# Three-layer graph network with mean aggregation, GRU update and edge attention

A Trainium2 kernel in raw Bass, and a series of changes to it. Each change is traced through the code, then its result is given.

The kernel is written with one instruction stream per engine inside an `nc.Block()`, and every order between streams comes from explicit semaphores. The attention layer needs one row of source logits per edge, held in `al3` by column of 128 edges. The first `ONEHOT_COLS` columns come from one-hot matmuls: SP loads `lows`, PE spreads them into PSUM, ACT and DVE turn them into `low_hots`, PE picks the logits, and DVE multiplies by `highs` and reduces, in `IT3` rounds of eight groups. The remaining columns are fetched by Pool's indirect DMAs through the rings `idx_stage` and `stage3`, which ACT fills and empties in quarters counted by `staged3`, `gathered3` and `all_logits`. DVE then adds the start logits in `aj`, takes a running maximum along each row, and ACT applies the exponential.

## The kernel

This version passes the check below. Parts that the changes do not touch are left out, as marked.

~~~python
from contextlib import ExitStack
import concourse.bass as bass
from concourse import mybir
from concourse.alu_op_type import AluOpType as ALU
ACT = mybir.ActivationFunctionType
F32 = mybir.dt.float32
BF16 = mybir.dt.bfloat16
I32 = mybir.dt.int32
AX = mybir.AxisListType.X
DVE_ENGINE = mybir.EngineType.DVE
def ceil_div(a, b):
    return -(-a // b)
def build(nc, x, src, dst, edge_type, edge_weight, mean_w, mean_b, msg_w, msg_b, embed, w_ih, w_hh,
          b_ih, b_hh, att_w, att, out):
    P = 128
    NODES, D = x.shape
    (EDGES,) = src.shape
    BLOCKS = ceil_div(NODES, P)
    LAST = NODES - (BLOCKS - 1) * P
    NPAD = BLOCKS * P
    CHUNKS = ceil_div(EDGES, P)
    EPAD = CHUNKS * P
    TAIL = EPAD - EDGES
    RING = 16
    HALF = RING // 2
    ITERS = ceil_div(CHUNKS + BLOCKS - 1, RING)
    STEPS = ITERS * RING
    CT = ceil_div(CHUNKS, P)
    CREST = CHUNKS - (CT - 1) * P
    KT = ceil_div(STEPS, P)
    KW = KT * P
    TYPES = embed.shape[0]
    ROW = D + TYPES
    NOBODY = 1 << 20
    EPS = 1e-5
    HEADS = att.shape[1]
    C = att.shape[2] // 2
    HA = 2 * HEADS
    ROW3 = D + HA
    BIG = 1.0e38
    IT3 = 35
    COLS3 = 2 * RING
    ONEHOT_COLS = IT3 * COLS3
    GATHER_COLS = CHUNKS - ONEHOT_COLS
    ROUNDS3 = ceil_div(GATHER_COLS, RING)
    TAIL3 = GATHER_COLS - (ROUNDS3 - 1) * RING
    G3 = 4
    GROUPS3 = COLS3 // G3
    LOWS = 2 * P
    HIGHS = ceil_div(BLOCKS, 2)
    HM = HEADS * HIGHS
    LNG = 6
    NLN = ceil_div(BLOCKS, LNG)
    COPIES = 8
    MROW = D + 1
    Q = 4
    GROUPS = STEPS // Q
    PIECE = LNG // 2
    PIECES = ceil_div(BLOCKS, PIECE)
    OUTSIDE = 200.0
    QW = 256
    NQ = ceil_div(NPAD, QW)
    NATT = ceil_div(BLOCKS, 3)
    FINAL = 7
    FB = BLOCKS // FINAL
    WL = 16 * (11 + 2 * HEADS)
    assert D == P and BLOCKS % FINAL == 0 and KT == CT and ROUNDS3 < IT3 and TAIL3 > 0
    ctx = ExitStack()
    with ctx:
        def sb(name, shape, dt=F32):
            return ctx.enter_context(nc.sbuf_tensor(name, shape, dt))
        def sem(name):
            return ctx.enter_context(nc.semaphore(name))
        def dram(name, shape, dt=F32):
            return nc.dram_tensor(name, shape, dt).ap()
# ... lines 76 to 86 left out
        X = sb("X", [P, BLOCKS, D])
# ... lines 88 to 91 left out
        H = sb("H", [P, BLOCKS, D])
# ... lines 93 to 114 left out
        pb = sb("pb", [P, CT])
        adv = sb("adv", [P, CT])
        adv_sum = sb("adv_sum", [P, CT])
        one13 = sb("one13", [P, BLOCKS])
        start_step = sb("start_step", [P, CT])
        pad_start = sb("pad_start", [P, 1])
        vw = sb("vw", [P, CT, 2], BF16)
        chunk_idx = sb("chunk_idx", [P, KT], I32)
        blk = sb("blk", [P, KT])
        neg_base = sb("neg_base", [P, KT])
        brow = sb("brow", [1, KW])
        off_row = sb("off_row", [1, KW], I32)
        stats = sb("stats", [P, BLOCKS, 6])
# ... lines 128 to 169 left out
        PS = ctx.enter_context(nc.psum_tensor("PS", [P, 8, 512], F32))
# ... lines 171 to 244 left out
        logits_written = sem("logits_written")
        starts_written = sem("starts_written")
        last_loaded = sem("last_loaded")
        first_back = sem("first_back")
        filled_back = sem("filled_back")
        staged3 = sem("staged3")
        gathered3 = [sem(f"gathered3_{q}") for q in range(RING // G3)]
        ring_cleared = sem("ring_cleared")
        src3_loaded = sem("src3_loaded")
        low_made = sem("low_made")
        low_turned = sem("low_turned")
        low_ready = sem("low_ready")
        low_stored = sem("low_stored")
# ... lines 258 to 294 left out
        AN = CHUNKS * HEADS
# ... lines 296 to 299 left out
        taken = [0]
        def part_of_msg(columns):
            taken[0] += columns
            return msg[:, taken[0] - columns:taken[0]]
        products = part_of_msg(2 * B3 * HM).rearrange("p (n s m) -> p n s m", n=2, m=HM)
        highs = part_of_msg(2 * B3 * HIGHS).rearrange("p (n s b) -> p n s b", n=2, b=HIGHS)
        apart = part_of_msg(2 * G3 * P).bitcast(BF16).rearrange("p (n k) -> p n k", n=4)
        low_hots = [part_of_msg(2 * G3 * P).bitcast(BF16).rearrange("p (n k) -> p n k", n=4) for v in range(2)]
        lows = type_step[0:1, 0:B3 * P].bitcast(BF16).rearrange("p (n s e) -> p n s e", n=2, e=P)
        parts3 = part_of_msg(3 * HM).bitcast(BF16).rearrange("p (a v m) -> p a v m", a=3, v=2)
        left3 = products[:, 0, 0:2, :]
        spread_bank = (0, 1, 6, 7)
        ones_row = flat_ring[0:1, KW:KW + P // 2].bitcast(BF16)
        dstT = onehot[:, 0:2 * Q, :]
        same = onehot[:, 2 * Q:4 * Q, :]
# ... lines 315 to 328 left out
        h_flat = H[:, :, :].rearrange("p b f -> p (b f)")
        def slot(u, w):
            return PS[:, u // 2, (u % 2) * 256:(u % 2) * 256 + w]
        block = ctx.enter_context(nc.Block())
        @block.sync
        def _(sp):
            sp.wait_ge(consts_set, 1)
            for n, (full, pad, tail) in enumerate(((dst_pad, dst, pad_i), (src_pad, src, pad_z), (type_pad, edge_type, pad_z),
                                                   (weight_pad, edge_weight, pad_f))):
                sp.dma_start(full[0:EDGES].rearrange("(a b) -> a b", a=16), pad.rearrange("(a b) -> a b", a=16)
                             ).then_inc(copied, 16)
                sp.dma_start(full[EDGES:EPAD].rearrange("(a b) -> a b", a=1), tail[:, :]).then_inc(copied, 16)
                if n == 0:
                    sp.wait_ge(ring_cleared, 1)
                    sp.dma_start(raw3[0:P - 1, 0:CHUNKS], src[0:(P - 1) * CHUNKS].rearrange("(p j) -> p j", p=P - 1)
                                 ).then_inc(src3_loaded, 16)
                    sp.dma_start(raw3[P - 1:P, 0:CHUNKS - TAIL], src[(P - 1) * CHUNKS:EDGES].rearrange("(p j) -> p j", p=1)
                                 ).then_inc(src3_loaded, 16)
            whole = (BLOCKS - 1) * P
            sp.dma_start(X[:, 0:BLOCKS - 1, :], x[0:whole, :].rearrange("(b p) f -> p b f", p=P)).then_inc(x_loaded, 16)
            sp.dma_start(X[0:LAST, BLOCKS - 1, :], x[whole:NODES, :]).then_inc(x_loaded, 16)
            sp.dma_start(w_mean[:, :, :], mean_w.rearrange("(a f) o -> f a o", a=2)).then_inc(w_loaded, 16)
            sp.dma_start(b_mean[:, :], mean_b.rearrange("(a o) -> a o", a=1).broadcast_to([P, D])
                         ).then_inc(w_loaded, 16)
# ... lines 353 to 363 left out
            def write_table(n, norm, groups):
                for g in groups:
                    sp.wait_ge(ln_relu, NLN * norm + g + 1)
                    b0, b1 = g * LNG, min(BLOCKS, (g + 1) * LNG)
                    sp.dma_start(tables[n][b0 * P:b1 * P, :].rearrange("(b p) f -> p b f", p=P),
                                 H[:, b0:b1, :]).then_inc(table_written, 16)
# ... lines 370 to 392 left out
            def load_rows3(i, q):
                sp.dma_start(rows3[:, q * Q:(q + 1) * Q, :],
                             edge_rows[bass.ds(i * RING + q * Q, Q), :, :].rearrange("k a e -> a k e")
                             ).then_inc(rows3_loaded[q], 16)
# ... lines 397 to 404 left out
            AHEAD = 6
# ... lines 406 to 418 left out
            sp.wait_ge(staged, 2 * ITERS * 2)
            sp.dma_start(dst3, dst_pad.rearrange("(p j) -> p j", p=P)).then_inc(last_loaded, 16)
            sp.dma_start(prev3[1:P, :], dst_pad[CHUNKS - 1:EPAD - 1].rearrange("(p j) -> p j", p=P - 1)
                         ).then_inc(last_loaded, 16)
            sp.dma_start(prev3[0:1, 1:CHUNKS], dst_pad[0:CHUNKS - 1].rearrange("(p j) -> p j", p=1)
                         ).then_inc(last_loaded, 16)
            with nc.allow_non_contiguous_dma("the first destination of each row"):
                sp.dma_start(first3[:, :], dst_pad.rearrange("(p j) -> p j", p=P)[:, 0:1]).then_inc(last_loaded, 16)
            sp.dma_start(src3[:, 0:CHUNKS], src_pad.rearrange("(p j) -> p j", p=P)).then_inc(last_loaded, 16)
            sp.wait_ge(att_stored, NATT)
            sp.dma_start(logit_table.rearrange("(b p) h -> p b h", p=P), HWv[:, :, D:ROW3]).then_inc(logits_written, 16)
            def load_lows(i, m):
                sp.dma_start(lows[:, m % 2, :, :], low_rows[bass.ds(i * COLS3 + m * 2 * G3, 2 * G3), :].unsqueeze(0)
                             ).then_inc(lows_loaded[m % 2], 16)
            def low_round(i, first):
                for m in range(first, COLS3 // (2 * G3)):
                    sp.wait_ge(low_spread, i * GROUPS3 + 2 * (m - 1))
                    load_lows(i, m)
            for m in range(2):
                load_lows(0, m)
            low_round(0, 2)
            with sp.Fori(1, IT3) as i:
                low_round(i, 0)
            sp.wait_ge(starts_written, 16 * BLOCKS)
            sp.dma_start(aj, start_logits.rearrange("(p j) h -> p (j h)", p=P)).then_inc(filled_back, 16)
            sp.wait_ge(sums_ready, 1)
            sp.dma_start(sums_dram.rearrange("(p j) h -> p (j h)", p=P), mx).then_inc(sums_written, 16)
            for n in range(FINAL):
                sp.wait_ge(out_ready, n + 1)
                b0, b1 = n * FB, min(BLOCKS - 1, (n + 1) * FB)
                sp.dma_start(out[b0 * P:b1 * P, :].rearrange("(b p) f -> p b f", p=P), X[:, b0:b1, :]).then_inc(out_written, 16)
            sp.dma_start(out[whole:NODES, :], X[0:LAST, BLOCKS - 1, :]).then_inc(out_written, 16)
            sp.wait_ge(out_written, 16 * (FINAL + 1))
        @block.gpsimd
        def _(pool):
# ... lines 454 to 456 left out
            pool.memset(X[:, BLOCKS - 1, :], 0.0)
            pool.memset(pad_f[:, :], 0.0).then_inc(consts_set, 1)
            pool.iota(iota_k[:, :], pattern=[[1, KW]], base=0, channel_multiplier=0,
                      allow_small_or_imprecise_dtypes=True)
# ... lines 461 to 466 left out
            with nc.allow_non_contiguous_dma("one number of each chunk"):
                for full, at, off in ((first_dst, 0, 0), (prev_dst, 1, P - 1)):
                    body, tail = P * P, (CT - 1) * P * P
                    pool.dma_start(full[at:P, 0:1], dst[off:off + (P - at) * P].rearrange("(p e) -> p e", e=P)[:, 0:1]
                                   ).then_inc(ends_loaded, 16)
                    lead = off - at * P
                    pool.dma_start(full[:, 1:CT - 1], dst[body + lead:tail + lead].rearrange("(t p e) -> p t e", p=P, e=P)[:, :, 0]
                                   ).then_inc(ends_loaded, 16)
                    pool.dma_start(full[0:CREST - 1, CT - 1:CT],
                                   dst[tail + lead:tail + lead + (CREST - 1) * P].rearrange("(p e) -> p e", e=P)[:, 0:1]
                                   ).then_inc(ends_loaded, 16)
                    z = tail + lead + (CREST - 1) * P
                    pool.dma_start(full[CREST - 1:CREST, CT - 1:CT], dst[z:z + 1].rearrange("(p e) -> p e", p=1)
                                   ).then_inc(ends_loaded, 16)
            pool.wait_ge(copied, 128)
            pool.wait_ge(chunks_known, 1)
            def gather_rows(n, pad):
                view = pad.rearrange("(c e) -> c e", e=P)
                dest = rows[n] if n == 3 else rows_i[n]
                for t in range(KT):
                    pool.indirect_dma_start(dest[:, t * P:(t + 1) * P], None, view,
                                            bass.IndirectOffsetOnAxis(ap=chunk_idx[:, t:t + 1], axis=0)
                                            ).then_inc(rows_gathered[n], 16)
# ... lines 490 to 505 left out
            def scatter(q):
                for s in range(Q):
                    u = q * Q + s
                    pool.indirect_dma_start(back[u % COPIES], bass.IndirectOffsetOnAxis(ap=idx_stage[:, u:u + 1], axis=0),
                                            sums_out[:, u % COPIES, :], None, compute_op=ALU.add
                                            ).then_inc(scattered[u % COPIES], 16)
# ... lines 512 to 523 left out
                                        ).then_inc(starts_written, 16)
            pool.wait_ge(logits_written, 16)
            pool.wait_ge(last_loaded, 80)
            pool.indirect_dma_start(first_logits[:, :], None, logit_table,
                                    bass.IndirectOffsetOnAxis(ap=first3[:, 0:1], axis=0)).then_inc(first_back, 16)
            def gather_round(i, columns):
                for q in range(ceil_div(columns, G3)):
                    pool.wait_ge(staged3, i * (RING // G3) + (q + 1))
                    pool.sem_inc(pool_passed, 1)
                    for u in range(q * G3, min(columns, (q + 1) * G3)):
                        pool.indirect_dma_start(stage3[:, u, :], None, logit_table,
                                                bass.IndirectOffsetOnAxis(ap=idx_stage[:, u:u + 1], axis=0)
                                                ).then_inc(gathered3[q], 16)
            with pool.Fori(0, ROUNDS3 - 1) as i:
                gather_round(i, RING)
            gather_round(ROUNDS3 - 1, TAIL3)
            pool.wait_ge(sums_written, 16)
            for b in range(BLOCKS):
                pool.indirect_dma_start(sumsN[:, b, :], None, sums_dram,
                                        bass.IndirectOffsetOnAxis(ap=end_i[:, b:b + 1], axis=0),
                                        bounds_check=EPAD - 1, oob_is_err=False).then_inc(sums_back[b // FB], 16)
        @block.scalar
        def _(act):
            def deviations(n, g):
                b0, b1 = g * LNG, min(BLOCKS, (g + 1) * LNG)
                act.wait_ge(ln_var, NLN * n + g + 1)
                act.activation(sd[:, b0:b1], ve[:, b0:b1], ACT.Sqrt).then_inc(ln_sd, 1)
            def normalize(n, g):
                act.wait_ge(ln_scale, NLN * n + g + 1)
                if g == 0 and n in (1, 3):
                    act.wait_ge(table_written, 16 * NLN * (1 if n == 1 else 2))
                for b in range(g * LNG, min(BLOCKS, (g + 1) * LNG)):
                    ins = act.activation(H[:, b, :], X[:, b, :], ACT.Relu, bias=nmr[:, b:b + 1], scale=rstd[:, b:b + 1])
                ins.then_inc(ln_relu, 1)
            def layer_norm(n):
                deviations(n, 0)
                for g in range(NLN):
                    if g < NLN - 1:
                        deviations(n, g + 1)
                    normalize(n, g)
            def store_h(n):
                for q in range(ceil_div(BLOCKS, 4)):
                    w = min(4, BLOCKS - 4 * q) * P
                    act.wait_ge(h_turned, ceil_div(BLOCKS, 4) * (n - 1) + q + 1)
                    act.activation(hT[:, q * 512:q * 512 + w], PS[:, q % 8, 0:w], ACT.Copy).then_inc(h_stored, 1)
            def edge_stages(turn):
                def stage(i, h):
                    act.activation(idx_stage[:, h * HALF:(h + 1) * HALF], src_idx[:, bass.ds(i * RING + h * HALF, HALF)],
                                   ACT.Copy).then_inc(staged, 1)
                for h in range(2):
                    stage(0, h)
                with act.Fori(0, ITERS - 1) as i:
                    for h in range(2):
                        act.wait_ge(summed, i * RING + (STEPS * turn + (h + 1) * HALF))
                        stage(i + 1, h)
            act.wait_ge(low_turned, 1)
            act.activation(lowT, PS[:, 4:8, :].rearrange("p a b -> p (a b)")[:, 0:KW], ACT.Copy).then_inc(low_ready, 1)
            layer_norm(0)
            act.wait_ge(parts_made, 1)
            act.activation(rows[1], rows_i[1], ACT.Copy).then_inc(rows_ready[1], 1)
            def turned_out(n, dest, want):
                act.wait_ge(rows_turned, want)
                base = 4 * (n % 2)
                flat = PS[:, base:base + 4, :].rearrange("p a b -> p (a b)")
                act.activation(dest[:, 0:KW], flat[:, 0:KW], ACT.Copy).then_inc(rows_stored, 1)
            turned_out(0, dst_rel, 1)
            turned_out(1, src_idx, 2)
# ... lines 591 to 600 left out
            GI = RING // Q
            def weigh(i, q):
                act.wait_ge(rows_picked, i * GI + (q + 1))
                for s in range(Q):
                    act.activation(picked[:, (q % 2) * Q + s, 0:D], PS[:, 2 + q % 2, s * P:(s + 1) * P], ACT.Copy,
                                   scale=w_step[:, bass.ds(i * RING + (q * Q + s), 1)])
                act.activation(picked[:, (q % 2) * Q:(q % 2 + 1) * Q, D], in_block[:, bass.ds(i * RING + q * Q, Q)], ACT.Copy
                               ).then_inc(rows_weighted, 1)
# ... lines 609 to 620 left out
            def back_round(i, first):
                for q in range(GI):
                    weigh(i, q)
                    if q or not first:
                        take(i if q else i - 1, (q - 1) % GI)
# ... lines 626 to 630 left out
            for g in range(NLN):
# ... lines 632 to 638 left out
                act.activation(meanT[:, g % 2, 0:w], PS[:, 2 * (g % 2):2 * (g % 2) + 2, :].rearrange("p a b -> p (a b)")[:, 0:w],
                               ACT.Copy).then_inc(mean_stored, 1)
                if g:
                    deviations(2, g - 1)
# ... lines 643 to 648 left out
            for q in range(ceil_div(BLOCKS, 4)):
                w = min(4, BLOCKS - 4 * q) * P
                act.wait_ge(types_turned, q + 1)
                act.activation(typesT[:, q * 512:q * 512 + w], PS[0:TYPES, q % 8, 0:w], ACT.Copy).then_inc(types_stored, 1)
            for q in range(ceil_div(NPAD, 512)):
                w = min(512, NPAD - 512 * q)
                act.wait_ge(msg_summed, q + 1)
                act.activation(msg[:, q * 512:q * 512 + w], PS[:, q % 2, 0:w], ACT.Copy).then_inc(msg_stored, 1)
            for q in range(NQ):
                w = min(QW, NPAD - QW * q)
# ... lines 659 to 661 left out
                pr = 2 + 2 * (q % 2)
                act.activation(gate[:, q % 2, 0, 0:w], PS[:, pr, 0:w], ACT.Sigmoid, bias=brz[:, 0:1]).then_inc(rz_ready, 1)
                act.activation(gate[:, q % 2, 1, 0:w], PS[:, pr, QW:QW + w], ACT.Sigmoid, bias=brz[:, 1:2]).then_inc(rz_ready, 1)
                act.wait_ge(n_summed, q + 1)
                act.activation(gate[:, q % 2, 2, 0:w], gate[:, q % 2, 3, 0:w], ACT.Tanh, bias=bcol[:, 2:3]).then_inc(n_ready, 1)
            layer_norm(3)
            store_h(3)
            for q in range(ceil_div(BLOCKS, 3)):
                k = min(3, BLOCKS - 3 * q)
                act.wait_ge(att_summed, q + 1)
                ins = act.activation(HWv[:, 3 * q:3 * q + k, :].rearrange("p b r -> p (b r)"), PS[:, q % 8, 0:k * ROW3], ACT.Copy)
                ins.then_inc(att_stored, 1)
            act.wait_ge(last_loaded, 80)
            def quarter(i, q):
                if isinstance(i, int) and i >= ROUNDS3 - 1:
                    return min(G3, max(0, TAIL3 - q * G3)) if i == ROUNDS3 - 1 else 0
                return G3
            def stage3_in(i, q):
                k = quarter(i, q)
                if k:
                    act.activation(idx_stage[:, q * G3:q * G3 + k], src3[:, bass.ds(i * RING + (ONEHOT_COLS + q * G3), k)],
                                   ACT.Copy).then_inc(staged3, 1)
            def stage3_out(i, q):
                k = quarter(i, q)
                if k:
                    act.wait_ge(gathered3[q], i * (16 * G3) + 16 * k)
                    act.activation(al3[:, bass.ds(i * RING + (ONEHOT_COLS + q * G3), k), :],
                                   stage3[:, q * G3:q * G3 + k, 0:HEADS], ACT.Copy).then_inc(all_logits, 1)
            def low_hots3(i, g):
                n = i * GROUPS3 + g
                act.wait_ge(low_spread, n + 1)
                if not (isinstance(i, int) and i == 0 and g < 4):
                    act.wait_ge(low_hot[1], n - 3)
                act.activation(apart[:, g % 4, :], PS[:, spread_bank[g % 4], :], ACT.Abs, bias=minus_p[:, 0:1]
                               ).then_inc(low_apart, 1)
                act.wait_ge(low_apart, n + 1)
                if not (isinstance(i, int) and i == 0 and g < 4):
                    act.wait_ge(picked3, n - 3)
                act.activation(low_hots[0][:, g % 4, :], apart[:, g % 4, :], ACT.Relu, bias=1.0, scale=-1.0
                               ).then_inc(low_hot[0], 1)
            def logit_round(i, gathers=True):
                for q in range(RING // G3):
                    if not isinstance(i, int) or i < IT3:
                        low_hots3(i, 2 * q)
                        low_hots3(i, 2 * q + 1)
                    if gathers:
                        stage3_out(i, q)
                    if gathers and quarter(i + 1 if isinstance(i, int) else i, q):
                        act.wait_ge(all_logits, i * (RING // G3) + (q + 1))
                        stage3_in(i + 1, q)
            for q in range(RING // G3):
                stage3_in(0, q)
            logit_round(0)
            with act.Fori(1, ROUNDS3 - 2) as i:
                logit_round(i)
            for i in range(ROUNDS3 - 2, ROUNDS3):
                logit_round(i)
            with act.Fori(ROUNDS3, IT3) as i:
                logit_round(i, gathers=False)
            act.wait_ge(exp_in, 1)
            act.activation(aj, aj, ACT.Exp).then_inc(exp_out, 1)
            act.wait_ge(exp_in, 2)
            act.activation(al[:, 0:AN], al[:, 0:AN], ACT.Exp).then_inc(exp_out, 1)
            act.wait_ge(exp_in, 3)
            act.activation(rowT[:, 5, :], rowT[:, 5, :], ACT.Exp).then_inc(exp_out, 1)
        @block.tensor
        def _(pe):
            pe.wait_ge(adv_ready, 1)
            pe.matmul(PS[:, 0, 0:CT], tri[:, :], adv[:, :], start=True, stop=False)
            pe.matmul(PS[:, 0, 0:CT], ones[:, :], adv_sum[:, :], start=False, stop=True).then_inc(adv_summed, 1)
            pe.wait_ge(low_made, 1)
            for t in range(KT):
# ... lines 734 to 750 left out
            def turn_rows(n):
                if n < 3:
                    pe.wait_ge(rows_ready[n], 1)
                else:
                    pe.wait_ge(rows_gathered[3], 16 * KT)
                if n >= 2:
                    pe.wait_ge(rows_stored, n - 1)
# ... lines 758 to 764 left out
            def turn_h(n):
                for q in range(ceil_div(BLOCKS, 4)):
                    if q >= 8:
                        pe.wait_ge(h_stored, ceil_div(BLOCKS, 4) * (n - 1) + q - 7)
                    k = min(4, BLOCKS - 4 * q)
                    pe.wait_ge(ln_relu, NLN * n + (4 * q + k - 1) // LNG + 1)
                    for j in range(k):
                        ins = pe.transpose(PS[:, q % 8, j * P:(j + 1) * P], H[:, 4 * q + j, :], ident[:, :])
                    ins.then_inc(h_turned, 1)
                pe.wait_ge(h_stored, ceil_div(BLOCKS, 4) * n)
            def edge_sums(turn):
                with pe.Fori(0, ITERS) as i:
# ... lines 777 to 798 left out
            GI = RING // Q
            def spread_group(i, q):
                pe.wait_ge(rows3_loaded[q], i * 16 + 16)
                if not (isinstance(i, int) and i == 0 and q == 0):
                    pe.wait_ge(same_raw, i * GI + q)
                r3 = rows3[:, q * Q:(q + 1) * Q, :].rearrange("a s e -> a (s e)")
                pe.matmul(PS[:, 0, :], pick[:, 0, :], r3, start=True, stop=True)
                pe.matmul(PS[:, 1, :], pick[:, 1, :], r3, start=True, stop=True).then_inc(spread, 1)
            def pick_rows(i, q, at):
                pe.wait_ge(picks_ready, i * GI + (q + 1))
                for s in range(Q):
                    ins = pe.matmul(PS[:, 2 + q % 2, s * P:(s + 1) * P], dstT[:, (q % 2) * Q + s, :],
                                    h_flat[:, bass.ds(at[q * Q + s], D)], start=True, stop=True)
                ins.then_inc(rows_picked, 1)
            def sum_equals(i, q):
                pe.wait_ge(rows_weighted, i * GI + (q + 1))
                pe.wait_ge(same_ready, i * GI + (q + 1))
                if not (isinstance(i, int) and i == 0 and q < 2):
                    pe.wait_ge(sums_taken, i * GI + (q - 1))
                for s in range(Q):
                    ins = pe.matmul(PS[:, 4 + 2 * (q % 2) + s // 2, (s % 2) * 256:(s % 2) * 256 + MROW],
                                    same[:, (q % 2) * Q + s, :], picked[:, (q % 2) * Q + s, :], start=True, stop=True)
                ins.then_inc(equals_summed, 1)
# ... lines 822 to 846 left out
            def turn_means(g):
                pe.wait_ge(mean_ready, g + 1)
                if g >= 2:
                    pe.wait_ge(mean_stored, g - 1)
                for j, b in enumerate(range(g * LNG, min(BLOCKS, (g + 1) * LNG))):
                    ins = pe.transpose(PS[:, 2 * (g % 2) + j // 4, (j % 4) * P:(j % 4 + 1) * P], acc_m[:, b, 0:D], ident[:, :])
                ins.then_inc(mean_turned, 1)
            def through_weights(g):
                pe.wait_ge(mean_stored, g + 1)
                if g >= 2:
                    pe.wait_ge(mean_added, g - 1)
                for j, b in enumerate(range(g * LNG, min(BLOCKS, (g + 1) * LNG))):
                    to = PS[:, 4 + 2 * (g % 2) + j // 4, (j % 4) * P:(j % 4 + 1) * P]
                    pe.matmul(to, hT[:, b * P:(b + 1) * P], w_mean[:, 0, :], start=True, stop=False)
                    ins = pe.matmul(to, meanT[:, g % 2, j * P:(j + 1) * P], w_mean[:, 1, :], start=False, stop=True)
                ins.then_inc(mean_summed, 1)
# ... lines 863 to 868 left out
            for q in range(ceil_div(BLOCKS, 4)):
# ... lines 870 to 874 left out
                ins.then_inc(types_turned, 1)
            pe.wait_ge(types_stored, ceil_div(BLOCKS, 4))
            for q in range(ceil_div(NPAD, 512)):
                w = min(512, NPAD - 512 * q)
# ... lines 879 to 881 left out
                pe.matmul(PS[:, q % 2, 0:w], emb_b[:, :], typesT[:, q * 512:q * 512 + w], start=False, stop=True
                          ).then_inc(msg_summed, 1)
            pe.wait_ge(msg_stored, ceil_div(NPAD, 512))
            def turn_gru(q):
                k = min(QW, NPAD - QW * q) // P
                pe.wait_ge(gru_ready, q + 1)
                if q >= 2:
                    pe.wait_ge(gru_added, q - 1)
                for j in range(k):
                    ins = pe.transpose(PS[:, q % 2, j * P:(j + 1) * P], gate[:, q % 2, 3, j * P:(j + 1) * P], ident[:, :])
                ins.then_inc(gru_turned, 1)
# ... lines 893 to 917 left out
                ins.then_inc(att_summed, 1)
            pe.wait_ge(att_stored, NATT)
            def spread_low(i, g):
                pe.wait_ge(lows_loaded[(g // 2) % 2], i * (16 * GROUPS3 // 4) + 16 * (g // 4 + 1))
                if not (isinstance(i, int) and i == 0 and g < 4):
                    pe.wait_ge(low_apart, i * GROUPS3 + (g - 3))
                pe.matmul(PS[:, spread_bank[g % 4], :], ones_row,
                          lows[:, (g // 2) % 2, (g % 2) * G3:(g % 2 + 1) * G3, :].rearrange("p s e -> p (s e)"),
                          start=True, stop=True).then_inc(low_spread, 1)
            def pick_logits(i, g):
                for v in range(2):
                    pe.wait_ge(low_hot[v], i * GROUPS3 + (g + 1))
                if not (isinstance(i, int) and i == 0 and g < 4):
                    pe.wait_ge(multiplied3, i * (GROUPS3 // 2) + (g // 2 - 1))
                for s in range(G3):
                    for v in range(2):
# ... lines 934 to 938 left out
            def pick_round(i, last):
                for g in range(GROUPS3):
                    if g + AHEAD3 < GROUPS3 or not last:
                        spread_low(i, g + AHEAD3)
                    pick_logits(i, g)
# ... lines 944 to 960 left out
        def _(dve):
            steps_of_dve = [0]
            def link(ins):
                steps_of_dve[0] += 1
                ins.then_inc(dve_done, 1)
                dve.wait_ge(dve_done, steps_of_dve[0])
            dve.wait_ge(consts_set, 2)
            dve.memset(flat_ring[:, 0:KW], 0.0).then_inc(ring_cleared, 1)
            dve.memset(ones[:, :], 1.0)
            dve.tensor_scalar(minus_p[:, :], pidx[:, :], -1.0, None, ALU.mult)
# ... lines 971 to 974 left out
            link(dve.tensor_scalar(pad_start[:, :], pidx[:, :], float(CREST), 1.0e6, ALU.is_ge, ALU.mult))
            dve.wait_ge(ends_loaded, 128)
            dve.tensor_scalar(dump[:, :], pidx[:, :], float(NPAD), None, ALU.add)
            dve.tensor_scalar(pick[:, 0, :], ones[0:3, :], pidx[0:3, 0:1], 2.0, ALU.mult, ALU.is_equal)
# ... lines 979 to 990 left out
            for t in range(CT):
                dve.memset(vw_before[:, t, 0:1], float(t))
            dve.wait_ge(src3_loaded, 32)
            link(dve.tensor_scalar(low_i, raw3, LOWS - 1, None, ALU.bitwise_and))
            dve.tensor_copy(flat_ring[:, 0:KW], low_i).then_inc(low_made, 1)
# ... lines 996 to 1009 left out
            link(dve.tensor_scalar(brow[:, :], brow[:, :], float(BLOCKS - 1), 0.0, ALU.min, ALU.max))
            dve.tensor_scalar(off_row[:, :], brow[:, :], float(ROW), None, ALU.mult).then_inc(chunks_known, 1)
            dve.wait_ge(chunks_known, 2)
            dve.memset(msg, 0.0).then_inc(zeros_ready, 1)
# ... lines 1014 to 1024 left out
            def scales(n, g):
                b0, b1 = g * LNG, min(BLOCKS, (g + 1) * LNG)
                dve.wait_ge(ln_sd, NLN * n + g + 1)
                link(dve.reciprocal(rstd[:, b0:b1], sd[:, b0:b1]))
                dve.scalar_tensor_tensor(out=nmr[:, b0:b1], in0=mv[:, b0:b1, 0], scalar=-1.0,
                                         in1=rstd[:, b0:b1], op0=ALU.mult, op1=ALU.mult).then_inc(ln_scale, 1)
            def layer_norm(n, update=None):
                for g in range(NLN):
                    if update:
                        link(update(slice(g * LNG, min(BLOCKS, (g + 1) * LNG))))
                    moments(n, g)
                    if g:
                        scales(n, g - 1)
                scales(n, NLN - 1)
# ... lines 1039 to 1068 left out
                def adds(i, h, at):
                    for s in range(HALF):
                        u = h * HALF + s
                        if u % 2 == 0:
                            dve.wait_ge(summed, i * RING + (STEPS * turn + u + 2))
                        dve.wait_ge(added, i * RING + (STEPS * turn + u))
                        a = acc[:, bass.ds(at[u], width)]
                        dve.tensor_tensor(a, a, slot(u, width), ALU.add).then_inc(added, 1)
# ... lines 1077 to 1094 left out
            edge_adds(0)
            dve.tensor_scalar(off_row[:, :], brow[:, :], float(D), None, ALU.mult).then_inc(places_scaled, 1)
            acc_r = acc[:, :].rearrange("p (b r) -> p b r", r=ROW)
            layer_norm(1, lambda bs: dve.tensor_tensor(X[:, bs, :], X[:, bs, :], acc_r[:, bs, 0:D], ALU.add))
# ... lines 1099 to 1101 left out
            GI = RING // Q
            def mark(i, q):
# ... lines 1104 to 1107 left out
                quad = lambda bank: PS[:, bank, :].rearrange("p (s e) -> p s e", s=Q)
                dve.tensor_scalar(dstT[:, gs, :], quad(0), pidx[:, 0:1], None, ALU.is_equal).then_inc(picks_ready, 1)
                dve.tensor_tensor(same[:, gs, :], quad(1), src_idx[:, k].unsqueeze(2).broadcast_to([P, Q, P]), ALU.is_equal
                                  ).then_inc(same_raw, 1)
# ... lines 1112 to 1155 left out
            def add_means(g):
                b0, b1 = g * LNG, min(BLOCKS, (g + 1) * LNG)
                dve.wait_ge(mean_summed, g + 1)
                xs = X[:, b0:b1, :].rearrange("p b f -> p (b f)")
                dve.tensor_tensor(xs, xs, PS[:, 4 + 2 * (g % 2):6 + 2 * (g % 2), :].rearrange("p a b -> p (a b)")[:, 0:(b1 - b0) * P],
                                  ALU.add).then_inc(mean_added, 1)
                dve.wait_ge(mean_added, g + 1)
                moments(2, g)
# ... lines 1164 to 1181 left out
            link(dve.memset(acc[:, 0:NPAD], 0.0))
            dve.wait_ge(h_stored, 2 * ceil_div(BLOCKS, 4))
            edge_adds(1)
            dve.memset(sumsN[:, :, :], 0.0)
            dve.wait_ge(last_loaded, 80)
            link(dve.tensor_tensor(not_start, dst3, prev3, ALU.is_equal))
            link(dve.memset(not_start[0:1, 0:1], 0.0))
            link(dve.tensor_scalar(start_low, not_start, -1.0, BIG, ALU.add, ALU.mult))
            dve.tensor_reduce(row_ends[:, HEADS:HEADS + 1], start_low, AX, ALU.min)
            link(dve.tensor_scalar(src3[:, 0:ONEHOT_COLS], src3[:, 0:ONEHOT_COLS], shift + 1, None, ALU.arith_shift_right))
            dve.memset(ones_row, 1.0)
            def gru_add(q):
                k = min(QW, NPAD - QW * q) // P
                dve.wait_ge(gru_turned, q + 1)
                dve.tensor_tensor(X[:, 2 * q:2 * q + k, :].rearrange("p b f -> p (b f)"),
                                  X[:, 2 * q:2 * q + k, :].rearrange("p b f -> p (b f)"), PS[:, q % 2, 0:k * P], ALU.add
                                  ).then_inc(gru_added, 1)
            for q in range(NQ):
# ... lines 1200 to 1225 left out
            link(dve.tensor_tensor(left3, left3, parts3[:, 0, :, :], ALU.subtract))
            link(dve.tensor_copy(parts3[:, 1, :, :], left3))
            link(dve.tensor_tensor(left3, left3, parts3[:, 1, :, :], ALU.subtract))
            dve.tensor_copy(parts3[:, 2, :, :], left3).then_inc(parts3_ready, 1)
            dve.wait_ge(parts3_ready, 1)
            def low_hots_second(i, g):
                dve.wait_ge(low_apart, i * GROUPS3 + (g + 1))
                if not (isinstance(i, int) and i == 0 and g < 4):
                    dve.wait_ge(picked3, i * GROUPS3 + (g - 3))
                dve.tensor_scalar(low_hots[1][:, g % 4, :], apart[:, g % 4, :], float(P), None, ALU.is_equal
                                  ).then_inc(low_hot[1], 1)
            def high_hots3(i, m):
                dve.tensor_tensor(highs[:, m % 2, :, :], iota_k[:, 0:HIGHS].unsqueeze(1).broadcast_to([P, B3, HIGHS]),
                                  src3[:, bass.ds(i * COLS3 + m * B3, B3)].unsqueeze(2).broadcast_to([P, B3, HIGHS]),
                                  ALU.is_equal).then_inc(high_hot, 1)
            def take_logits(i, last):
                M3 = GROUPS3 // 2
                for m in range(M3):
                    more = m < M3 - 1 or not last
                    if more:
                        low_hots_second(i, 2 * m + 2)
                        low_hots_second(i, 2 * m + 3)
                    dve.wait_ge(high_hot, i * M3 + (m + 1))
                    dve.wait_ge(picked3, i * GROUPS3 + (2 * m + 2))
                    dve.tensor_tensor(
                        products[:, m % 2, :, :].rearrange("p s (h b) -> p s h b", h=HEADS),
                        PS[:, 2 + 2 * (m % 2):4 + 2 * (m % 2), :].rearrange("p c (s m) -> p (c s) m", m=P)[:, :, 0:HM].rearrange(
                            "p s (h b) -> p s h b", h=HEADS),
                        highs[:, m % 2, :, :].unsqueeze(2).broadcast_to([P, B3, HEADS, HIGHS]),
                        ALU.mult).then_inc(multiplied3, 1)
                    if more:
                        high_hots3(i, m + 1)
                    dve.wait_ge(multiplied3, i * M3 + (m + 1))
                    dve.tensor_reduce(al3[:, bass.ds(i * COLS3 + m * B3, B3), :],
                                      products[:, m % 2, :, :].rearrange("p s (h b) -> p s h b", h=HEADS), AX, ALU.add
                                      ).then_inc(picked_logits, 1)
            low_hots_second(0, 0)
            low_hots_second(0, 1)
# ... lines 1264 to 1267 left out
            take_logits(IT3 - 1, True)
            dve.wait_ge(picked_logits, IT3 * GROUPS3 // 2)
            dve.wait_ge(first_back, 16)
            dve.wait_ge(filled_back, 16)
            for h in range(HEADS):
                ins = dve.tensor_tensor_scan(aj3[:, :, h], not_start, aj3[:, :, h], first_logits[:, HEADS + h:HEADS + h + 1],
                                             ALU.mult, ALU.add)
            link(ins)
            dve.wait_ge(all_logits, (ROUNDS3 - 1) * (RING // G3) + ceil_div(TAIL3, G3))
            a = al[:, 0:AN]
            link(dve.tensor_tensor(a, a, aj, ALU.add))
            link(dve.scalar_tensor_tensor(out=a, in0=a, scalar=0.2, in1=a, op0=ALU.mult, op1=ALU.max))
            for h in range(HEADS):
                ins = dve.tensor_tensor_scan(mx3[:, :, h], start_low, al3[:, 0:CHUNKS, h], -BIG, ALU.add, ALU.max)
            link(ins)
            dve.tensor_copy(row_ends[:, 0:HEADS], mx3[:, CHUNKS - 1, :])
            for h in range(1, HEADS):
                dve.tensor_copy(row_ends[:, HEADS + h:HEADS + h + 1], row_ends[:, HEADS:HEADS + 1])
            dve.tensor_copy(carry[:, 0:1], pidx[:, :]).then_inc(ends_turn, 1)
            dve.wait_ge(turned3, 1)
            link(dve.tensor_copy(rowT[:, 0:2, :].rearrange("p a b -> p (a b)"), PS[0:HEADS, 0, 0:2 * P]))
# ... lines 1289 to 1297 left out
            link(dve.tensor_tensor(aj[:, 0:HEADS], carry[:, 0:HEADS], mx[:, 0:HEADS], ALU.subtract))
            dve.tensor_tensor(aj3, aj3, start_low.unsqueeze(2).broadcast_to([P, CHUNKS, HEADS]), ALU.add).then_inc(exp_in, 1)
            dve.tensor_tensor(a, a, mx, ALU.subtract).then_inc(exp_in, 1)
            link(dve.tensor_tensor(rowT[:, 5, :], rowT[:, 2, :], rowT[:, 3, :], ALU.subtract))
# ... lines 1302 to 1305 left out
            link(ins)
            dve.tensor_copy(row_ends[:, 2 * HEADS:3 * HEADS], mx3[:, CHUNKS - 1, :]).then_inc(ends_turn, 1)
            dve.wait_ge(turned3, 3)
            link(dve.tensor_copy(rowT[:, 4, :], PS[0:HEADS, 2, 0:P]))
# ... lines 1310 to 1327 left out
_NAMES = ["x", "src", "dst", "edge_type_9", "edge_weight1", "L1_gnn_W", "L1_gnn_b", "L2_gnn_W_msg", "L2_gnn_b_msg",
          "L2_gnn_edge_embed", "L2_gnn_W_ih", "L2_gnn_W_hh", "L2_gnn_b_ih", "L2_gnn_b_hh", "L3_gnn_weight", "L3_gnn_att"]
def kernel(**inputs):
# ... lines 1331 to 1335 left out
    for name in _NAMES:
# ... lines 1337 to 1340 left out
        args.append(nc.dram_tensor(f"in_{name}", a.shape, mybir.dt.from_np(a.dtype), kind="ExternalInput").ap())
    out = nc.dram_tensor("out", inputs["x"].shape, F32, kind="ExternalOutput").ap()
# ... lines 1343 to 1345 left out
~~~

## The check

Each version is built for the chip and then run in the instruction-level simulator with its race detector on. The run must end, and the outputs must be finite and agree with the reference within bounds. A version can fail by a data race (a PSUM bank conflict among them), a semaphore race, a deadlock, NaN or inf, wrong values, a read of memory that it has not written, or a refusal by the build. The simulator fills memory that was never written with NaN and refuses most reads of bytes that still belong to an earlier tile.

## Change 1, to the kernel above

This one passes the check and is taken as given; a later change starts from it.

~~~diff
--- before.py
+++ after.py
@@ -248,7 +248,7 @@
         first_back = sem("first_back")
         filled_back = sem("filled_back")
         staged3 = sem("staged3")
-        gathered3 = [sem(f"gathered3_{q}") for q in range(RING // G3)]
+        gathered3 = [sem(f"gathered3_{q}") for q in range(4)]
         ring_cleared = sem("ring_cleared")
         src3_loaded = sem("src3_loaded")
         low_made = sem("low_made")
~~~

## Change 2, to the kernel above

~~~diff
--- before.py
+++ after.py
@@ -118,6 +118,7 @@
         one13 = sb("one13", [P, BLOCKS])
         start_step = sb("start_step", [P, CT])
         pad_start = sb("pad_start", [P, 1])
+        second = pad_start
         vw = sb("vw", [P, CT, 2], BF16)
         chunk_idx = sb("chunk_idx", [P, KT], I32)
         blk = sb("blk", [P, KT])
@@ -303,9 +304,9 @@
             return msg[:, taken[0] - columns:taken[0]]
         products = part_of_msg(2 * B3 * HM).rearrange("p (n s m) -> p n s m", n=2, m=HM)
         highs = part_of_msg(2 * B3 * HIGHS).rearrange("p (n s b) -> p n s b", n=2, b=HIGHS)
-        apart = part_of_msg(2 * G3 * P).bitcast(BF16).rearrange("p (n k) -> p n k", n=4)
+        apart = part_of_msg(G3 * P).bitcast(BF16).rearrange("p (n k) -> p n k", n=2)
         low_hots = [part_of_msg(2 * G3 * P).bitcast(BF16).rearrange("p (n k) -> p n k", n=4) for v in range(2)]
-        lows = type_step[0:1, 0:B3 * P].bitcast(BF16).rearrange("p (n s e) -> p n s e", n=2, e=P)
+        lows = part_of_msg(B3 * P)[0:1, :].bitcast(BF16).rearrange("p (n s e) -> p n s e", n=2, e=P)
         parts3 = part_of_msg(3 * HM).bitcast(BF16).rearrange("p (a v m) -> p a v m", a=3, v=2)
         left3 = products[:, 0, 0:2, :]
         spread_bank = (0, 1, 6, 7)
@@ -690,14 +691,12 @@
             def low_hots3(i, g):
                 n = i * GROUPS3 + g
                 act.wait_ge(low_spread, n + 1)
-                if not (isinstance(i, int) and i == 0 and g < 4):
-                    act.wait_ge(low_hot[1], n - 3)
-                act.activation(apart[:, g % 4, :], PS[:, spread_bank[g % 4], :], ACT.Abs, bias=minus_p[:, 0:1]
+                act.activation(apart[:, g % 2, :], PS[:, spread_bank[g % 4], :], ACT.Abs, bias=minus_p[:, 0:1]
                                ).then_inc(low_apart, 1)
                 act.wait_ge(low_apart, n + 1)
                 if not (isinstance(i, int) and i == 0 and g < 4):
                     act.wait_ge(picked3, n - 3)
-                act.activation(low_hots[0][:, g % 4, :], apart[:, g % 4, :], ACT.Relu, bias=1.0, scale=-1.0
+                act.activation(low_hots[0][:, g % 4, :], apart[:, g % 2, :], ACT.Relu, bias=1.0, scale=-1.0
                                ).then_inc(low_hot[0], 1)
             def logit_round(i, gathers=True):
                 for q in range(RING // G3):
@@ -921,6 +920,7 @@
                 pe.wait_ge(lows_loaded[(g // 2) % 2], i * (16 * GROUPS3 // 4) + 16 * (g // 4 + 1))
                 if not (isinstance(i, int) and i == 0 and g < 4):
                     pe.wait_ge(low_apart, i * GROUPS3 + (g - 3))
+                    pe.wait_ge(low_hot[1], i * GROUPS3 + (g - 3))
                 pe.matmul(PS[:, spread_bank[g % 4], :], ones_row,
                           lows[:, (g // 2) % 2, (g % 2) * G3:(g % 2 + 1) * G3, :].rearrange("p s e -> p (s e)"),
                           start=True, stop=True).then_inc(low_spread, 1)
@@ -1190,6 +1190,7 @@
             dve.tensor_reduce(row_ends[:, HEADS:HEADS + 1], start_low, AX, ALU.min)
             link(dve.tensor_scalar(src3[:, 0:ONEHOT_COLS], src3[:, 0:ONEHOT_COLS], shift + 1, None, ALU.arith_shift_right))
             dve.memset(ones_row, 1.0)
+            dve.tensor_scalar(second[:, :], pidx[:, :], float(P), None, ALU.add)
             def gru_add(q):
                 k = min(QW, NPAD - QW * q) // P
                 dve.wait_ge(gru_turned, q + 1)
@@ -1229,10 +1230,10 @@
             dve.tensor_copy(parts3[:, 2, :, :], left3).then_inc(parts3_ready, 1)
             dve.wait_ge(parts3_ready, 1)
             def low_hots_second(i, g):
-                dve.wait_ge(low_apart, i * GROUPS3 + (g + 1))
+                dve.wait_ge(low_spread, i * GROUPS3 + (g + 1))
                 if not (isinstance(i, int) and i == 0 and g < 4):
                     dve.wait_ge(picked3, i * GROUPS3 + (g - 3))
-                dve.tensor_scalar(low_hots[1][:, g % 4, :], apart[:, g % 4, :], float(P), None, ALU.is_equal
+                dve.tensor_scalar(low_hots[1][:, g % 4, :], PS[:, spread_bank[g % 4], :], second[:, 0:1], None, ALU.is_equal
                                   ).then_inc(low_hot[1], 1)
             def high_hots3(i, m):
                 dve.tensor_tensor(highs[:, m % 2, :, :], iota_k[:, 0:HIGHS].unsqueeze(1).broadcast_to([P, B3, HIGHS]),
~~~

The change halves `apart` to two slots, moves `lows` into `msg`, and has `low_hots_second` compare the spread PSUM bank with `second` instead of reading `apart`. Two things are to be checked: whether `spread_low` overwrites a `spread_bank` bank only after both engines have read it, and whether the part of `msg` given to `lows` exists and is free when `load_lows` first writes it.

`spread_low` writes `PS[:, spread_bank[g % 4], :]`, so a bank returns every fourth group. Before the rewrite PE waits on `low_apart` and `low_hot[1]`, both for `i * GROUPS3 + (g - 3)`, so ACT's Abs and DVE's compare of the old contents are complete. For `lows`, `part_of_msg(B3 * P)` moves `taken` on, so its columns are its own, and `load_lows(0, m)` stands behind `sp.wait_ge(att_stored, NATT)`, raised by ACT after its GRU loop. The width of `msg` is not printed; as far as the printed lines go, both places hold.

What remains is the two readers against each other. `spread_low(0, 0)` fills bank 0 and raises `low_spread` to 1. ACT's Abs waits `act.wait_ge(low_spread, n + 1)` with n = 0, and `low_hots_second(0, 0)` waits on `low_spread` for 1 too. The other guards skip round 0 with g below 4.

One increment releases both engines, and both read 512 columns of bank 0 on all 128 partitions with no wait between them. By the Trainium skill's PSUM page two engines on one bank and quadrant collide, reads against reads included, so the two reads race.

Verdict: it fails with a data race.

Result: the version failed with a data race.

~~~text
PsumBankConflict: PSUM bank conflict (core 0): Activation READ(PS) and the earlier DVE READ(PS) both use PSUM bank 0, partitions 0-31, and nothing orders them: the earlier instruction is DVE instruction #7482 and engine Activation is only synchronized with DVE instructions through #7481. Two engines may not access one 2048-byte PSUM bank within the same 32-partition quadrant at the same time, reads included and whether or not their bytes overlap (here partitions 0-127 on DVE and 0-127 on Activation): the bank is one single-ported RAM per partition and the hardware does not arbitrate. On trn2 the NEFF runs to completion and NRT reports TRAINIUM_NC_ERROR_TYPE_PSUM_COLLISION (NRT_EXEC_COMPLETED_WITH_ERR, code 1004), a colliding read can return corrupted data and a colliding Activation or DVE write is mostly dropped; measured for every pairing of a PE write, an Activation read or write and a DVE read or write in one block, clean across quadrants and across banks. Order the two with a semaphore wait, or put them on different banks. (neuron-cc's scheduler fences such pairs, in a pass concourse does not run; Tile serializes the accesses to each PSUM bank.)
[cut]
~~~

## Change 3, on top of change 1

~~~diff
--- before.py
+++ after.py
@@ -38,12 +38,15 @@
     HA = 2 * HEADS
     ROW3 = D + HA
     BIG = 1.0e38
-    IT3 = 35
+    IT3 = 37
     COLS3 = 2 * RING
     ONEHOT_COLS = IT3 * COLS3
     GATHER_COLS = CHUNKS - ONEHOT_COLS
-    ROUNDS3 = ceil_div(GATHER_COLS, RING)
-    TAIL3 = GATHER_COLS - (ROUNDS3 - 1) * RING
+    QUARTER = 3
+    RING3 = 4 * QUARTER
+    ROUNDS3 = ceil_div(GATHER_COLS, RING3)
+    TAIL3 = GATHER_COLS - (ROUNDS3 - 1) * RING3
+    LATE3 = 4
     G3 = 4
     GROUPS3 = COLS3 // G3
     LOWS = 2 * P
@@ -64,7 +67,7 @@
     FINAL = 7
     FB = BLOCKS // FINAL
     WL = 16 * (11 + 2 * HEADS)
-    assert D == P and BLOCKS % FINAL == 0 and KT == CT and ROUNDS3 < IT3 and TAIL3 > 0
+    assert D == P and BLOCKS % FINAL == 0 and KT == CT and LATE3 + ROUNDS3 <= IT3 and TAIL3 > 0
     ctx = ExitStack()
     with ctx:
         def sb(name, shape, dt=F32):
@@ -527,15 +530,15 @@
             pool.indirect_dma_start(first_logits[:, :], None, logit_table,
                                     bass.IndirectOffsetOnAxis(ap=first3[:, 0:1], axis=0)).then_inc(first_back, 16)
             def gather_round(i, columns):
-                for q in range(ceil_div(columns, G3)):
-                    pool.wait_ge(staged3, i * (RING // G3) + (q + 1))
+                for q in range(ceil_div(columns, QUARTER)):
+                    pool.wait_ge(staged3, i * 4 + (q + 1))
                     pool.sem_inc(pool_passed, 1)
-                    for u in range(q * G3, min(columns, (q + 1) * G3)):
+                    for u in range(q * QUARTER, min(columns, (q + 1) * QUARTER)):
                         pool.indirect_dma_start(stage3[:, u, :], None, logit_table,
                                                 bass.IndirectOffsetOnAxis(ap=idx_stage[:, u:u + 1], axis=0)
                                                 ).then_inc(gathered3[q], 16)
             with pool.Fori(0, ROUNDS3 - 1) as i:
-                gather_round(i, RING)
+                gather_round(i, RING3)
             gather_round(ROUNDS3 - 1, TAIL3)
             pool.wait_ge(sums_written, 16)
             for b in range(BLOCKS):
@@ -674,19 +677,19 @@
             act.wait_ge(last_loaded, 80)
             def quarter(i, q):
                 if isinstance(i, int) and i >= ROUNDS3 - 1:
-                    return min(G3, max(0, TAIL3 - q * G3)) if i == ROUNDS3 - 1 else 0
-                return G3
+                    return min(QUARTER, max(0, TAIL3 - q * QUARTER)) if i == ROUNDS3 - 1 else 0
+                return QUARTER
             def stage3_in(i, q):
                 k = quarter(i, q)
                 if k:
-                    act.activation(idx_stage[:, q * G3:q * G3 + k], src3[:, bass.ds(i * RING + (ONEHOT_COLS + q * G3), k)],
-                                   ACT.Copy).then_inc(staged3, 1)
+                    act.activation(idx_stage[:, q * QUARTER:q * QUARTER + k],
+                                   src3[:, bass.ds(i * RING3 + (ONEHOT_COLS + q * QUARTER), k)], ACT.Copy).then_inc(staged3, 1)
             def stage3_out(i, q):
                 k = quarter(i, q)
                 if k:
-                    act.wait_ge(gathered3[q], i * (16 * G3) + 16 * k)
-                    act.activation(al3[:, bass.ds(i * RING + (ONEHOT_COLS + q * G3), k), :],
-                                   stage3[:, q * G3:q * G3 + k, 0:HEADS], ACT.Copy).then_inc(all_logits, 1)
+                    act.wait_ge(gathered3[q], i * (16 * QUARTER) + 16 * k)
+                    act.activation(al3[:, bass.ds(i * RING3 + (ONEHOT_COLS + q * QUARTER), k), :],
+                                   stage3[:, q * QUARTER:q * QUARTER + k, 0:HEADS], ACT.Copy).then_inc(all_logits, 1)
             def low_hots3(i, g):
                 n = i * GROUPS3 + g
                 act.wait_ge(low_spread, n + 1)
~~~

The change raises `IT3` to 37, gathers the remaining columns in quarters of `QUARTER` columns, and adds `LATE3` to the assertion. Two things are to be checked: whether the DVE's wait on `all_logits` before the add into `a` covers every gathered column of `al3`, and whether `gather_round`, `stage3_in` and `stage3_out` agree on columns and counts in every quarter, the tail included.

DVE waits for `(ROUNDS3 - 1) * (RING // G3) + ceil_div(TAIL3, G3)`: four per full round and a tail counted in fours. `stage3_out` increments four times per full round and once per three columns of the tail. For `TAIL3` from 1 to 12 the wait equals the increments or is one short, so it can be met. Another chain covers the rest: `take_logits(IT3 - 1, True)` needs `picked3` at 36 * 8 + 8 = 296, `pick_logits` waits for `low_hot[0]` at 296, and ACT supplies that in iteration 36. The assertion holds `ROUNDS3` to 33, so the last `stage3_out`, in iteration 32 or earlier, is ahead of that Relu on ACT, whose queue the PSUM page of the Trainium skill calls strict FIFO.

A full `gather_round` has ceil(12 / 3) = 4 quarters of three gathers, so `gathered3[q]` grows by 48; `stage3_out` waits for `i * (16 * QUARTER) + 16 * k`. In the tail both sides take min(3, TAIL3 - 3q) columns. Slots 3q to 3q + 2 are refilled only after `all_logits` reaches 4i + q + 1.

Verdict: it passes the check.

Result: the version passed the check.

## Change 4, on top of change 3

~~~diff
--- before.py
+++ after.py
@@ -702,25 +702,25 @@
                     act.wait_ge(picked3, n - 3)
                 act.activation(low_hots[0][:, g % 4, :], apart[:, g % 4, :], ACT.Relu, bias=1.0, scale=-1.0
                                ).then_inc(low_hot[0], 1)
-            def logit_round(i, gathers=True):
-                for q in range(RING // G3):
-                    if not isinstance(i, int) or i < IT3:
-                        low_hots3(i, 2 * q)
-                        low_hots3(i, 2 * q + 1)
+            def logit_round(i, gathers):
+                for q in range(4):
+                    for g in range(q * GROUPS3 // 4, (q + 1) * GROUPS3 // 4):
+                        low_hots3(i, g)
                     if gathers:
-                        stage3_out(i, q)
-                    if gathers and quarter(i + 1 if isinstance(i, int) else i, q):
-                        act.wait_ge(all_logits, i * (RING // G3) + (q + 1))
-                        stage3_in(i + 1, q)
-            for q in range(RING // G3):
+                        r = i - LATE3
+                        stage3_out(r, q)
+                        if quarter(r + 1 if isinstance(r, int) else r, q):
+                            act.wait_ge(all_logits, r * 4 + (q + 1))
+                            stage3_in(r + 1, q)
+            for q in range(4):
                 stage3_in(0, q)
-            logit_round(0)
-            with act.Fori(1, ROUNDS3 - 2) as i:
-                logit_round(i)
-            for i in range(ROUNDS3 - 2, ROUNDS3):
-                logit_round(i)
-            with act.Fori(ROUNDS3, IT3) as i:
-                logit_round(i, gathers=False)
+            logit_round(0, False)
+            with act.Fori(1, LATE3) as i:
+                logit_round(i, False)
+            with act.Fori(LATE3, LATE3 + ROUNDS3 - 2) as i:
+                logit_round(i, True)
+            for i in range(LATE3 + ROUNDS3 - 2, IT3):
+                logit_round(i, i < LATE3 + ROUNDS3)
             act.wait_ge(exp_in, 1)
             act.activation(aj, aj, ACT.Exp).then_inc(exp_out, 1)
             act.wait_ge(exp_in, 2)
@@ -1276,7 +1276,7 @@
                 ins = dve.tensor_tensor_scan(aj3[:, :, h], not_start, aj3[:, :, h], first_logits[:, HEADS + h:HEADS + h + 1],
                                              ALU.mult, ALU.add)
             link(ins)
-            dve.wait_ge(all_logits, (ROUNDS3 - 1) * (RING // G3) + ceil_div(TAIL3, G3))
+            dve.wait_ge(all_logits, (ROUNDS3 - 1) * 4 + ceil_div(TAIL3, QUARTER))
             a = al[:, 0:AN]
             link(dve.tensor_tensor(a, a, aj, ALU.add))
             link(dve.scalar_tensor_tensor(out=a, in0=a, scalar=0.2, in1=a, op0=ALU.mult, op1=ALU.max))
~~~

The change starts the rounds of `stage3_out` `LATE3` iterations later in `logit_round`, and counts the DVE's final `all_logits` wait in units of `QUARTER`. Two things are to be checked: whether `r` takes each round from 0 to `ROUNDS3 - 1` once with the right `quarter` size, and whether that final wait equals the number of increments that `stage3_out` makes.

`logit_round(0, False)` and `act.Fori(1, LATE3)` take iterations 0 to 3 without gathers. `act.Fori(LATE3, LATE3 + ROUNDS3 - 2)` gives r from 0 to ROUNDS3 - 3; r is no Python int there, so `quarter` returns 3, right for r and for r + 1. The Python loop adds r = ROUNDS3 - 2, a full round whose `stage3_in` takes the tail sizes, and r = ROUNDS3 - 1, the tail, whose next `quarter` is 0. The flag `i < LATE3 + ROUNDS3` then stops the gathers, and the assertion puts that last round at iteration 36 or earlier. Trips are 1 + 3 + (ROUNDS3 - 2) + (35 - ROUNDS3) = 37, each with eight `low_hots3` groups, so every r comes once.

`stage3_out` increments `all_logits` four times in each of ROUNDS3 - 1 full rounds. In the tail it does so for each q with TAIL3 - 3q above 0, which is `ceil_div(TAIL3, QUARTER)` times. The DVE wait is that sum exactly. The wait before `stage3_in(r + 1, q)` asks for 4r + q + 1, reached by the `stage3_out(r, q)` just ahead of it on ACT.

Verdict: it passes the check.

Result: the version passed the check.

## Change 5, on top of change 3

~~~diff
--- before.py
+++ after.py
@@ -46,7 +46,7 @@
     RING3 = 4 * QUARTER
     ROUNDS3 = ceil_div(GATHER_COLS, RING3)
     TAIL3 = GATHER_COLS - (ROUNDS3 - 1) * RING3
-    LATE3 = 4
+    LATE3 = 5
     G3 = 4
     GROUPS3 = COLS3 // G3
     LOWS = 2 * P
@@ -440,10 +440,12 @@
             for m in range(2):
                 load_lows(0, m)
             low_round(0, 2)
-            with sp.Fori(1, IT3) as i:
+            with sp.Fori(1, IT3 // 2 - 2) as i:
                 low_round(i, 0)
             sp.wait_ge(starts_written, 16 * BLOCKS)
             sp.dma_start(aj, start_logits.rearrange("(p j) h -> p (j h)", p=P)).then_inc(filled_back, 16)
+            with sp.Fori(IT3 // 2 - 2, IT3) as i:
+                low_round(i, 0)
             sp.wait_ge(sums_ready, 1)
             sp.dma_start(sums_dram.rearrange("(p j) h -> p (j h)", p=P), mx).then_inc(sums_written, 16)
             for n in range(FINAL):
@@ -702,25 +704,25 @@
                     act.wait_ge(picked3, n - 3)
                 act.activation(low_hots[0][:, g % 4, :], apart[:, g % 4, :], ACT.Relu, bias=1.0, scale=-1.0
                                ).then_inc(low_hot[0], 1)
-            def logit_round(i, gathers=True):
-                for q in range(RING // G3):
-                    if not isinstance(i, int) or i < IT3:
-                        low_hots3(i, 2 * q)
-                        low_hots3(i, 2 * q + 1)
+            def logit_round(i, gathers):
+                for q in range(4):
+                    for g in range(q * GROUPS3 // 4, (q + 1) * GROUPS3 // 4):
+                        low_hots3(i, g)
                     if gathers:
-                        stage3_out(i, q)
-                    if gathers and quarter(i + 1 if isinstance(i, int) else i, q):
-                        act.wait_ge(all_logits, i * (RING // G3) + (q + 1))
-                        stage3_in(i + 1, q)
-            for q in range(RING // G3):
+                        r = i - LATE3
+                        stage3_out(r, q)
+                        if quarter(r + 1 if isinstance(r, int) else r, q):
+                            act.wait_ge(all_logits, r * 4 + (q + 1))
+                            stage3_in(r + 1, q)
+            for q in range(4):
                 stage3_in(0, q)
-            logit_round(0)
-            with act.Fori(1, ROUNDS3 - 2) as i:
-                logit_round(i)
-            for i in range(ROUNDS3 - 2, ROUNDS3):
-                logit_round(i)
-            with act.Fori(ROUNDS3, IT3) as i:
-                logit_round(i, gathers=False)
+            logit_round(0, False)
+            with act.Fori(1, LATE3) as i:
+                logit_round(i, False)
+            with act.Fori(LATE3, LATE3 + ROUNDS3 - 2) as i:
+                logit_round(i, True)
+            for i in range(LATE3 + ROUNDS3 - 2, IT3):
+                logit_round(i, i < LATE3 + ROUNDS3)
             act.wait_ge(exp_in, 1)
             act.activation(aj, aj, ACT.Exp).then_inc(exp_out, 1)
             act.wait_ge(exp_in, 2)
@@ -1276,7 +1278,11 @@
                 ins = dve.tensor_tensor_scan(aj3[:, :, h], not_start, aj3[:, :, h], first_logits[:, HEADS + h:HEADS + h + 1],
                                              ALU.mult, ALU.add)
             link(ins)
-            dve.wait_ge(all_logits, (ROUNDS3 - 1) * (RING // G3) + ceil_div(TAIL3, G3))
+            with dve.Fori(IT3 // 2, IT3 - 1) as i:
+                take_logits(i, False)
+            take_logits(IT3 - 1, True)
+            dve.wait_ge(picked_logits, IT3 * GROUPS3 // 2)
+            dve.wait_ge(all_logits, (ROUNDS3 - 1) * 4 + ceil_div(TAIL3, QUARTER))
             a = al[:, 0:AN]
             link(dve.tensor_tensor(a, a, aj, ALU.add))
             link(dve.scalar_tensor_tensor(out=a, in0=a, scalar=0.2, in1=a, op0=ALU.mult, op1=ALU.max))
~~~

The change delays the gathered rounds by `LATE3`, now 5, splits the `low_round` loop around the `aj` load, and adds `take_logits` rounds after the `aj3` scans. Two things are to be checked: whether every `take_logits` round runs exactly once on its own round's `PS` and `highs`, and whether the wait on `starts_written` can be met with the later `lows` loads queued behind it.

The lines `take_logits(IT3 - 1, True)` and `dve.wait_ge(picked_logits, IT3 * GROUPS3 // 2)` still stand ahead of the `aj3` scans. That call is round 36; its last step waits for `multiplied3` at 36 * 4 + 4 = 148, and the next wait asks for 148 reduces, all 37 rounds. The added `dve.Fori(IT3 // 2, IT3 - 1)` and call then take rounds 18 to 36 a second time.

In added round 18 with m = 0, the multiply writes `products[:, 0]`. The guard before the reduce, `dve.wait_ge(multiplied3, i * M3 + (m + 1))`, asks for 73 while the counter already stands at 148. It passes without this multiply, and `dve.tensor_reduce` reads the slot with no semaphore after its writer: a data race on `products`. The multiply also uses `PS` banks left by round 36, so `al3` would be wrong; the race comes first, since outputs are compared only at the end.

On SP, `starts_written` is raised by Pool DMAs queued before `pool.wait_ge(logits_written, 16)`, so rounds 16 to 36 of `low_round` do follow.

Verdict: it fails with a data race.

Result: the version failed with a data race.

~~~text
RaceCondition: Single-core race (core 0)
READ(big) without proper synchronization with prior op WRITE(big) which is DVE instruction #8227, but this READ is only synchronized with DVE instructions through #8224.
Prior Instruction I-7480 : DVE TensorTensor wait:S[picked3]>=R[DVE_tmp_7477] out=[dt.float32@big_set+6272:[[12544, 128], [1, 800]]] in=[dt.float32@PS_set+1024:[[4096, 128], [128, 8], [1, 100]], dt.float32@big_set+7872:[[12544, 128], [25, 8], [0, 4], [1, 25]]] op=AluOpType.mult  update:S[multiplied3]++1
Current Instruction I-7491 : DVE TensorReduce out=[dt.float32@big_set:R[DVE_tmp_7496][[12544, 128], [1, 32]]] in=[dt.float32@big_set+6272:[[12544, 128], [25, 32], [1, 25]]] op=AluOpType.add axis=AxisListType.X  update:S[picked_logits]++1
~~~

## Change 6, on top of change 3

~~~diff
--- before.py
+++ after.py
@@ -46,7 +46,7 @@
     RING3 = 4 * QUARTER
     ROUNDS3 = ceil_div(GATHER_COLS, RING3)
     TAIL3 = GATHER_COLS - (ROUNDS3 - 1) * RING3
-    LATE3 = 4
+    LATE3 = 5
     G3 = 4
     GROUPS3 = COLS3 // G3
     LOWS = 2 * P
@@ -335,18 +335,18 @@
         block = ctx.enter_context(nc.Block())
         @block.sync
         def _(sp):
+            sp.wait_ge(ring_cleared, 1)
+            sp.dma_start(raw3[0:P - 1, 0:CHUNKS], src[0:(P - 1) * CHUNKS].rearrange("(p j) -> p j", p=P - 1)
+                         ).then_inc(src3_loaded, 16)
+            sp.dma_start(raw3[P - 1:P, 0:CHUNKS - TAIL], src[(P - 1) * CHUNKS:EDGES].rearrange("(p j) -> p j", p=1)
+                         ).then_inc(src3_loaded, 16)
             sp.wait_ge(consts_set, 1)
-            for n, (full, pad, tail) in enumerate(((dst_pad, dst, pad_i), (src_pad, src, pad_z), (type_pad, edge_type, pad_z),
-                                                   (weight_pad, edge_weight, pad_f))):
+            sp.wait_ge(ends_loaded, 128)
+            for full, pad, tail in ((dst_pad, dst, pad_i), (src_pad, src, pad_z), (type_pad, edge_type, pad_z),
+                                    (weight_pad, edge_weight, pad_f)):
                 sp.dma_start(full[0:EDGES].rearrange("(a b) -> a b", a=16), pad.rearrange("(a b) -> a b", a=16)
                              ).then_inc(copied, 16)
                 sp.dma_start(full[EDGES:EPAD].rearrange("(a b) -> a b", a=1), tail[:, :]).then_inc(copied, 16)
-                if n == 0:
-                    sp.wait_ge(ring_cleared, 1)
-                    sp.dma_start(raw3[0:P - 1, 0:CHUNKS], src[0:(P - 1) * CHUNKS].rearrange("(p j) -> p j", p=P - 1)
-                                 ).then_inc(src3_loaded, 16)
-                    sp.dma_start(raw3[P - 1:P, 0:CHUNKS - TAIL], src[(P - 1) * CHUNKS:EDGES].rearrange("(p j) -> p j", p=1)
-                                 ).then_inc(src3_loaded, 16)
             whole = (BLOCKS - 1) * P
             sp.dma_start(X[:, 0:BLOCKS - 1, :], x[0:whole, :].rearrange("(b p) f -> p b f", p=P)).then_inc(x_loaded, 16)
             sp.dma_start(X[0:LAST, BLOCKS - 1, :], x[whole:NODES, :]).then_inc(x_loaded, 16)
@@ -702,25 +702,25 @@
                     act.wait_ge(picked3, n - 3)
                 act.activation(low_hots[0][:, g % 4, :], apart[:, g % 4, :], ACT.Relu, bias=1.0, scale=-1.0
                                ).then_inc(low_hot[0], 1)
-            def logit_round(i, gathers=True):
-                for q in range(RING // G3):
-                    if not isinstance(i, int) or i < IT3:
-                        low_hots3(i, 2 * q)
-                        low_hots3(i, 2 * q + 1)
+            def logit_round(i, gathers):
+                for q in range(4):
+                    for g in range(q * GROUPS3 // 4, (q + 1) * GROUPS3 // 4):
+                        low_hots3(i, g)
                     if gathers:
-                        stage3_out(i, q)
-                    if gathers and quarter(i + 1 if isinstance(i, int) else i, q):
-                        act.wait_ge(all_logits, i * (RING // G3) + (q + 1))
-                        stage3_in(i + 1, q)
-            for q in range(RING // G3):
+                        r = i - LATE3
+                        stage3_out(r, q)
+                        if quarter(r + 1 if isinstance(r, int) else r, q):
+                            act.wait_ge(all_logits, r * 4 + (q + 1))
+                            stage3_in(r + 1, q)
+            for q in range(4):
                 stage3_in(0, q)
-            logit_round(0)
-            with act.Fori(1, ROUNDS3 - 2) as i:
-                logit_round(i)
-            for i in range(ROUNDS3 - 2, ROUNDS3):
-                logit_round(i)
-            with act.Fori(ROUNDS3, IT3) as i:
-                logit_round(i, gathers=False)
+            logit_round(0, False)
+            with act.Fori(1, LATE3) as i:
+                logit_round(i, False)
+            with act.Fori(LATE3, LATE3 + ROUNDS3 - 2) as i:
+                logit_round(i, True)
+            for i in range(LATE3 + ROUNDS3 - 2, IT3):
+                logit_round(i, i < LATE3 + ROUNDS3)
             act.wait_ge(exp_in, 1)
             act.activation(aj, aj, ACT.Exp).then_inc(exp_out, 1)
             act.wait_ge(exp_in, 2)
@@ -1276,7 +1276,7 @@
                 ins = dve.tensor_tensor_scan(aj3[:, :, h], not_start, aj3[:, :, h], first_logits[:, HEADS + h:HEADS + h + 1],
                                              ALU.mult, ALU.add)
             link(ins)
-            dve.wait_ge(all_logits, (ROUNDS3 - 1) * (RING // G3) + ceil_div(TAIL3, G3))
+            dve.wait_ge(all_logits, (ROUNDS3 - 1) * 4 + ceil_div(TAIL3, QUARTER))
             a = al[:, 0:AN]
             link(dve.tensor_tensor(a, a, aj, ALU.add))
             link(dve.scalar_tensor_tensor(out=a, in0=a, scalar=0.2, in1=a, op0=ALU.mult, op1=ALU.max))
~~~

The change issues the `raw3` loads first, makes the padded copies wait for `ends_loaded`, and starts the gathered rounds `LATE3`, now 5, iterations later. Two things are to be checked: whether `ring_cleared` and `ends_loaded` can reach their waited values before the sync queue issues anything else, and whether `logit_round` takes every `r` up to `ROUNDS3 - 1` within `IT3` iterations.

SP opens with `sp.wait_ge(ring_cleared, 1)`. DVE raises it with the memset of `flat_ring[:, 0:KW]`, directly behind `dve.wait_ge(consts_set, 2)`, a count whose printed increment is Pool's memset of `pad_f`. For `ends_loaded`, Pool issues two passes of four DMAs, 8 * 16 = 128, reading `dst` itself and standing ahead of `pool.wait_ge(copied, 128)`. No printed line makes either count wait for an SP copy, so both are reached. The eight copies then still bring `copied` to 128, and the two `raw3` loads bring `src3_loaded` to 32, after the memset that raises `ring_cleared`.

Iterations 0 to 4 of `logit_round` carry no gathers. `act.Fori(LATE3, LATE3 + ROUNDS3 - 2)` gives r from 0 to ROUNDS3 - 3 with three columns per quarter, and the Python loop gives ROUNDS3 - 2 and the tail ROUNDS3 - 1. The assertion `LATE3 + ROUNDS3 <= IT3` holds `ROUNDS3` to 32, so the tail lies in iteration 36 or earlier. `stage3_out` increments `all_logits` (ROUNDS3 - 1) * 4 + `ceil_div(TAIL3, QUARTER)` times, exactly what DVE awaits.

Verdict: it passes the check.

Result: the version passed the check.
